# A change to a kernel

A Trainium2 kernel in raw Bass for eight cores. Each change is traced through the code before it is run; then its result is given, and at the end why.

## The inputs

From the reference program:

~~~python
kernel_name = 'mk_macaron_d1_jaxref_1024_391525'
def setup_inputs(seed: int = 0):
    np.random.seed(seed)
    _w = jnp.asarray
    def _L0_attn_setup():
        import jax, jax.numpy as jnp
        import numpy as np
        H = 16
        WIN = 256
        key = jax.random.key(seed)
        k1, k2, k3, k4 = jax.random.split(key, 4)
        B, N, C = (2, 4096, 1024)
        x = jax.random.normal(k1, (B, N, C), dtype=jnp.float32)
        w_qkv = jax.random.normal(k2, (C, 3 * C), dtype=jnp.float32) * 0.02
        w_proj = jax.random.normal(k3, (C, C), dtype=jnp.float32) * 0.02
        b_proj = jax.random.normal(k4, (C,), dtype=jnp.float32) * 0.02
        return {'x': x, 'w_qkv': w_qkv, 'w_proj': w_proj, 'b_proj': b_proj}
    _L0_attn_in = _L0_attn_setup()
    def _L0_ffn_setup():
        import jax, jax.numpy as jnp
        import numpy as np
        B, S, H, E = (4, 2048, 1024, 8)
        key = jax.random.key(seed)
        k1, k2, k3 = jax.random.split(key, 3)
        scale_w = 1.0 / np.sqrt(H)
        return {'x': jax.random.normal(k1, (B, S, H), dtype=jnp.float32), 'router_w': jax.random.normal(k2, (H, E), dtype=jnp.float32) * scale_w, 'router_b': jnp.zeros((E,), dtype=jnp.float32), 'expert_w': jax.random.normal(k3, (E, H, H), dtype=jnp.float32) * scale_w, 'expert_b': jnp.zeros((E, H), dtype=jnp.float32)}
    _L0_ffn_in = _L0_ffn_setup()
    _d = {
        "L0_attn_x": _L0_attn_in["x"],
        "L0_attn_w_qkv": _L0_attn_in["w_qkv"],
        "L0_attn_w_proj": _L0_attn_in["w_proj"],
        "L0_attn_b_proj": _L0_attn_in["b_proj"],
        "L0_ffn_router_w": _L0_ffn_in["router_w"],
        "L0_ffn_router_b": _L0_ffn_in["router_b"],
        "L0_ffn_expert_w": _L0_ffn_in["expert_w"],
        "L0_ffn_expert_b": _L0_ffn_in["expert_b"],
    }
    _x0 = _d["L0_attn_x"]
    _d["L0_attn_x"] = jax.random.normal(jax.random.fold_in(jax.random.key(seed), 1), (32, 2048, 1024), dtype=_x0.dtype)
    del _x0
    return _d
~~~

## The kernel

This version passes the check below. Parts that the changes do not touch are left out, as marked.

~~~python
import numpy as np
import concourse.bass as bass
import concourse.mybir as mybir
from concourse.bass_utils import run_bass_kernel_spmd
F32 = mybir.dt.float32
BF16 = mybir.dt.bfloat16
U32 = mybir.dt.uint32
I32 = mybir.dt.int32
AF = mybir.ActivationFunctionType
ALU = mybir.AluOpType
AX = mybir.AxisListType
B_TOT, S, DM = 32, 2048, 1024
H, DH = 16, 64
NCORE = 8
NSEQ = B_TOT // NCORE
NB = S // 128
NBLK = NSEQ * NB
KC = DM // 128
NE = 8
EPS = 1e-5
NT = NSEQ * S
BAT = 4
NBAT = NBLK // BAT
NPAGE = NBLK + NE - 1
FAR = 1.0e9
LAG = 3
TURN = 2
R_XA = 5
R_XNA = 12
U0, U1 = -20, 4 * NBLK + 28
def chunks_of(b):
    return [c for c in range(3) if 0 <= b % NB + c - 1 < NB]
def fill_units():
    out = []
    for u in range(U0, U1):
        g, j = (u + 12) // 8, (u + 12) % 8
        old = u - TURN
        if 0 <= old < 4 * NBLK:
# ... lines 39 to 41 left out
        for kind, at in (("t2", -17), ("t3", 12)):
# ... lines 43 to 53 left out
        for half, at in ((0, LAG + 4), (1, LAG + 5)):
# ... lines 55 to 57 left out
def by_dve(kind, which):
    return kind in ("proj", "lg", "rk", "t", "t2", "t3")
UNITS = fill_units()
PARTS = {p: i for i, p in enumerate(
    [(27, "P"), (28, "P"), (29, "P"), (29, "Y"), (30, "P"), (32, "P"), (33, "P"), (33, "Y"), (34, "P"), (34, "X"),
     (34, "Y"), (35, "P"), (36, "P"), (37, "P"), (37, "Y"), (38, "P"), (38, "X")])}
UNIT_AT = {(kind, which): i for i, (_, _, kind, which) in enumerate(UNITS)}
BY_ACT = [0]
BY_DVE = [0]
# ... lines 67 to 69 left out
STEP_UNITS = {(u, at): [] for u in range(U0, U1) for at in range(2)}
for _i, _x in enumerate(UNITS):
    STEP_UNITS[_x[0], _x[1]].append(_i)
NUNIT = 3
def unit_bank(i):
    return 5 + i % NUNIT
class Queue:
    def __init__(self, eng):
        self.e = eng
        self.seen = {}
    def wait_ge(self, sem, n):
        if n > self.seen.get(sem.name, 0):
            self.e.wait_ge(sem, n)
            self.seen[sem.name] = n
    def landed(self, sems, i):
        if i >= 0:
            self.wait_ge(sems[i % len(sems)], 16 * (i // len(sems) + 1))
    def landed_upto(self, sems, n):
        for j in range(len(sems)):
            done = len(range(j, n, len(sems)))
            self.wait_ge(sems[j], 16 * done)
class K:
    pass
def unit_done(q, k, kind, which):
    q.wait_ge(k.s_u, UNIT_AT[kind, which] + 1)
def unit_out(q, k, i):
    _, _, kind, which = UNITS[i]
    if by_dve(kind, which):
        q.wait_ge(k.s_ud, BY_DVE[i] + 1)
    else:
        q.wait_ge(k.s_ua, BY_ACT[i] + 1)
def const_layout():
    at, out = 0, {}
    for name, n in (("desc", BAT * NE), ("tri", 72), ("p128", 1), ("evec", NE), ("eps", 1), ("none", NPAGE), ("tok", 2 * NBLK),
                    ("ln2", 1), ("zero", 1)):
        out[name] = (at, at + n)
        at += n
    return out, at
CONST, NCONST = const_layout()
def build_nc():
    nc = bass.Bass("TRN2", target_bir_lowering=False)
    k = K()
    k.x_d = nc.dram_tensor("x", [NT, DM], F32, kind="ExternalInput").ap()
    k.y_d = nc.dram_tensor("y", [NT + 512, DM], F32, kind="ExternalOutput").ap()
    k.wqkv_d = nc.dram_tensor("wqkv", [128, KC, 3 * DM], F32, kind="ExternalInput").ap()
    k.wproj_d = nc.dram_tensor("wproj", [128, KC, DM], F32, kind="ExternalInput").ap()
    k.bproj_d = nc.dram_tensor("bproj", [1, DM], F32, kind="ExternalInput").ap()
    k.rw_d = nc.dram_tensor("rw", [128, KC, NE], F32, kind="ExternalInput").ap()
    k.rb_d = nc.dram_tensor("rb", [1, NE], F32, kind="ExternalInput").ap()
    k.ew_d = nc.dram_tensor("ew", [16, 128, NE, 512], F32, kind="ExternalInput").ap()
    k.eb_d = nc.dram_tensor("eb", [2, NE * 512], F32, kind="ExternalInput").ap()
    k.cf_d = nc.dram_tensor("cf", [128, NCONST], F32, kind="ExternalInput").ap()
    k.cb_d = nc.dram_tensor("cb", [128, 640], BF16, kind="ExternalInput").ap()
    k.xs_d = nc.dram_tensor("xs", [NPAGE * 128, DM], BF16, kind="ExternalOutput").ap()
    k.ys_d = nc.dram_tensor("ys", [NPAGE * 128, DM], BF16, kind="ExternalOutput").ap()
    k.x2_d = nc.dram_tensor("x2", [NT + 512, DM], BF16, kind="ExternalOutput").ap()
    k.meta_d = nc.dram_tensor("meta", [NPAGE * 128, 2], F32, kind="ExternalOutput").ap()
    k.wkc_d = nc.dram_tensor("wkc", [16, 128, NE * 512], BF16, kind="ExternalOutput").ap()
    k.ebc_d = nc.dram_tensor("ebc", [2, 128, NE * 512], BF16, kind="ExternalOutput").ap()
    held = []
    def sb(name, shape, dtype):
        t = nc.sbuf_tensor(name, shape, dtype)
        held.append(t)
        return t.__enter__()
    def drop(n):
        while len(held) > n:
            held.pop().__exit__(None, None, None)
    def sem(name):
        s = nc.semaphore(name)
        held.append(s)
        return s.__enter__()
    def sems(name, n):
        return [sem(f"{name}{i}") for i in range(n)]
    k.cf = sb("cf_sb", [128, NCONST], F32)
    k.cb = sb("cb_sb", [128, 640], BF16)
    k.rw = sb("rw_sb", [128, KC, NE], BF16)
    k.rb = sb("rb_sb", [128, NE], F32)
    k.bproj = sb("bproj_sb", [128, DM], BF16)
    k.slot = sb("slot", [128, 2, NBLK], U32)
    k.gate = sb("gate", [128, 2, NBLK], F32)
    k.tabcol = sb("tabcol", [128, 2], BF16)
# ... lines 151 to 154 left out
    k.inv = sb("inv", [128, 3, 2, 1], F32)
    k.nmi = sb("nmi", [128, 2, 2], F32)
# ... lines 157 to 175 left out
    k.lc = sb("lc", [128, NE], F32)
    k.nxt = sb("nxt", [128, 1], F32)
    k.te = sb("te", [128, NE], F32)
    k.tf = sb("tf", [128, 1], F32)
    k.nmin = sb("nmin", [128, 4, 4], F32)
    k.sums = sb("sums", [128, 4, 4], F32)
    k.rec = sb("rec", [128, 4, 4], F32)
    k.meta = sb("meta_sb", [128, NBLK, 2], F32)
    k.mz = sb("meta_zero", [128, 2 * NPAGE], F32)
    shared = len(held)
    k.wk = [[sb(f"wk{i}", [128, NE * 512], BF16) for i in range(16)], [None] * 16]
    k.eb = [[sb(f"eb{i}_sb", [128, NE * 512], BF16) for i in range(2)], [None] * 2]
    experts = len(held)
    k.xa = sb("xa", [128, R_XA, DM], F32)
    k.xna = sb("xna", [128, R_XNA, DM], BF16)
    k.xnaT = sb("xnaT", [128, 2, KC, 128], BF16)
    drop(experts)
    k.xpg = [sb("xpg", [128, 3, DM], BF16), None]
    k.xsT = [sb("xsT", [128, 2, KC, 128], BF16), None]
    k.yst = sb("yst", [128, 3, DM], BF16)
    drop(shared)
    k.ysg = sb("ysg", [128, 2, DM], BF16)
    k.xb = sb("xb", [128, 2, DM], F32)
    k.xn2 = sb("xn2", [128, 2, DM], BF16)
    k.xnT = sb("xnT", [128, 2, KC, 256], BF16)
    k.wv = sb("wv", [128, KC, DM], BF16)
    k.v = sb("vtok", [128, 8, DM], BF16)
    k.x1 = sb("x1", [128, 8, DM], BF16)
    k.xn3 = sb("xn3", [128, 8, DM], BF16)
    k.kT = sb("kT", [128, KC, 6 * 128], BF16)
    k.qT = sb("qT", [128, KC, 6 * 128], BF16)
    k.p = sb("p", [128, 4, 4 * 384], BF16)
    k.pT = sb("pT", [128, 4, 12, 128], BF16)
    k.wp = sb("wp", [128, KC, DM], BF16)
    k.aT = sb("aT", [128, 2, KC, 128], BF16)
    k.xn3T = sb("xn3T", [128, 2, KC, 128], BF16)
    k.wqk = sb("wqk", [128, KC, 2 * DM], BF16)
    drop(shared)
    for i in range(9):
        k.wk[1][i] = sb(f"wl{i}", [128, NE * 512], BF16)
    k.z = sb("z", [128, 3, DM], F32)
    sb("unused", [128, 2, DM], BF16)
    for i in range(9, 12):
        k.wk[1][i] = sb(f"wl{i}", [128, NE * 512], BF16)
    for i in range(2):
        k.eb[1][i] = sb(f"el{i}_sb", [128, NE * 512], BF16)
    k.x2g = sb("x2g", [128, 4, DM], BF16)
    k.yo = sb("yo", [128, 3, DM], F32)
    k.xsT[1] = sb("xlT", [128, 2, KC, 128], BF16)
    k.xpg[1] = sb("xlg", [128, 3, DM], BF16)
    k.mt = sb("mt", [128, NPAGE, 2], F32)
    k.me = sb("me", [128, NPAGE], F32)
    k.ix = sb("ix", [128, NPAGE], U32)
    sb("unused2", [128, 2048 - 16 * NPAGE], mybir.dt.uint8)
    for i in range(12, 16):
        k.wk[1][i] = sb(f"wl{i}", [128, NE * 512], BF16)
    drop(shared)
    ps = nc.psum_tensor("PS", [128, 4096], F32)
# ... lines 234 to 236 left out
    pt = nc.psum_tensor("PT", [128, 8192], BF16)
    held.append(pt)
    k.pt = pt.__enter__()
    k.s_c = sems("const", 5)
    k.s_eb = sems("expert_bias", 2)
    k.s_wk = sems("expert_w", 16)
    k.s_wl = sem("expert_w_again")
    k.s_el = sem("expert_bias_again")
    k.s_wb = sems("attn_w", 4)
    k.s_xa = sems("xa_in", R_XA)
    k.s_tp = sem("xa_turned")
    k.s_xe = sem("xa_T")
    k.s_sc = [sems("scatterA", R_XNA), sems("scatterC", 8)]
    k.s_xpg = sems("page_in", 3)
    k.s_pgT = sem("page_turned")
    k.s_pge = sem("page_evicted")
    k.s_ys = sems("ys_out", 3)
    k.s_tr = sem("table_turned")
    k.s_tab = sem("table_row")
    k.s_g = sems("ysg_in", 2)
    k.s_xb = sems("xb_in", 2)
    k.s_x2o = sems("x2_out", 8)
    k.s_mz = sem("meta_zero")
    k.s_mzo = sem("meta_cleared")
    k.s_ms = sems("meta_out", 8)
    k.s_mt = sems("meta_in", 3)
    k.s_wc = sem("expert_copy")
    k.s_x2g = sems("x2_gathered", 4)
    k.s_ix = sem("page_tokens")
    k.s_z = sem("x2_with_bias")
    k.s_y = sems("y_out", 3)
    k.s_mv = sems("ln_stats", 3)
    k.s_inv = sems("ln_inv", 3)
    k.s_xn = sems("ln_done", 3)
    k.s_lg = sem("logits")
    k.s_ls = sem("logits_shifted")
# ... lines 273 to 278 left out
    k.s_xl = sem("experts_done")
# ... lines 280 to 299 left out
    return nc
def bank(k, i, off=0, width=512):
    return k.ps[:, 512 * i + off:512 * i + off + width]
def cf(k, name, p=128):
    a, b = CONST[name]
    return k.cf[0:p, a:b]
def logit_cols(m):
    return 512 * (m % 2)
def rank_cols(m):
    return 512 * (2 + m % 2)
GROUPS = [(0, 8), (8, 40), (40, NPAGE)]
class ExpertOffsets:
    def __init__(self, eng):
        self.e = eng
        self.reg = eng.alloc_register("expert")
    def load(self, entry):
        self.e.reg_load(self.reg, entry)
        return self.e.snap(self.reg, min_val=0, max_val=(NE - 1) * 512)
    def give_back(self, v, aps):
        for ap in aps:
            self.e.free_register(bass.RegisterHandle(self.e.lower_ap(ap).regref, self.e.engine))
        self.e.free_register(self.e.lower_val(v * 2))
        self.e.free_register(v.val)
def tensor_program(q, k):
    t = q.e
    def logits(b, src, at):
        for kk in range(KC):
            i = t.matmul(k.ps[:, at:at + NE], src[:, kk, :], k.rw[:, kk, :], start=(kk == 0), stop=(kk == KC - 1))
        return i
    def ranks(m, at):
        q.wait_ge(k.s_oh, m + 1)
        oh = k.oh[:, m % 2, :, :]
        tri, ones = k.cb[:, 0:128], k.cb[:, 128:256]
        for j in range(BAT + 1):
            out = k.ps[:, at + NE * j:at + NE * (j + 1)]
            if j < BAT:
                i = t.matmul(out, tri, oh[:, j, :], start=True, stop=(j == 0))
            for a in range(j):
                i = t.matmul(out, ones, oh[:, a, :], start=(a == 0 and j == BAT), stop=(a == j - 1))
        return i
    def turn_page(n):
        c = n // NPAGE
        q.landed(k.s_xpg, n)
        q.wait_ge(k.s_pge, n - 1)
        for kk in range(KC):
            at = 1024 * (6 + n % 2) + 128 * kk
            m = t.transpose(k.pt[:, at:at + 128], k.xpg[c][:, n % 3, 128 * kk:128 * kk + 128], k.cb[:, 256:384])
        m.then_inc(k.s_pgT, 1)
    offsets = ExpertOffsets(t)
    def experts(c):
        q.wait_ge(k.s_te, c + 1)
        q.wait_ge(k.s_e, 16 * NBLK * c)
        t.matmul(k.ps[0:1, 0:128], k.tabcol[:, c:c + 1], k.cb[:, 256:384], start=True, stop=True).then_inc(k.s_tr, 1)
        q.wait_ge(k.s_tab, c + 1)
        v = offsets.load(k.tabrow[0:1, c, 0:1])
        turn_page(c * NPAGE)
        for i in range(NPAGE):
            n = c * NPAGE + i
            if i + 1 < NPAGE:
                turn_page(n + 1)
            if i == 0:
                for j in range(16 * (c == 0)):
                    q.wait_ge(k.s_wk[j], 16)
                if c:
                    q.wait_ge(k.s_wl, 256)
            q.wait_ge(k.s_pge, n + 1)
            q.wait_ge(k.s_bias, 2 * (n - 3) + 2)
            aps = [k.wk[c][j][:, bass.ds(v, 512)] for j in range(16)]
            ahead = None
            for kk in range(KC):
                for half in range(2):
                    m = t.matmul(bank(k, 2 * (n % 3) + half), k.xsT[c][:, n % 2, kk, :], aps[2 * kk + half],
                                 start=(kk == 0), stop=(kk == KC - 1))
                if kk == 3 and i + 1 < NPAGE:
                    ahead = offsets.load(k.tabrow[0:1, c, i + 1:i + 2])
            m.then_inc(k.s_xl, 1)
            offsets.give_back(v, aps)
            v = ahead
# ... lines 378 to 394 left out
        for at, n, j in runs:
# ... lines 396 to 407 left out
    def unit(i):
        _, _, kind, which = UNITS[i]
# ... lines 410 to 413 left out
        if kind == "t":
# ... lines 415 to 417 left out
            for j in range(n):
                at = 128 * (pair * n + j)
                m = t.transpose(k.pt[:, 1024 * out + 128 * j:1024 * out + 128 * j + 128], k.p[:, old % 4, at:at + 128], ident)
        elif kind == "t2":
            b = which[0]
            q.wait_ge(k.s_xn[1], b + 1)
            for j in range(KC):
                m = t.transpose(k.pt[:, 1024 * out + 128 * j:1024 * out + 128 * j + 128], k.xn2[:, b % 2, 128 * j:128 * j + 128], ident)
        elif kind == "t3":
            b = which[0]
            q.wait_ge(k.s_xn[2], b + 1)
            for j in range(KC):
                m = t.transpose(k.pt[:, 1024 * out + 128 * j:1024 * out + 128 * j + 128], k.xn3[:, b % 8, 128 * j:128 * j + 128], ident)
        elif kind == "lg":
            b = which[0]
            unit_out(q, k, UNIT_AT["t3", (b, 0)])
            m = logits(b, k.xn3T[:, b % 2, :, :], 512 * out)
        elif kind == "rk":
            m = ranks(which[0], 512 * out)
        elif kind == "qk":
            g, j = which
            f0 = 2 * (j // 2) + 8 * (j % 2)
            for blk in (2 * g, 2 * g + 1):
                unit_out(q, k, UNIT_AT["t2", (blk, 0)])
            q.landed(k.s_wb[j % 2:j % 2 + 1], 0)
            for a in range(2):
                for kk in range(KC):
                    m = t.matmul(bank(k, out, 256 * a, 256), k.wqk[:, kk, 128 * (f0 + a):128 * (f0 + a + 1)],
                                 k.xnT[:, g % 2, kk, :], start=(kk == 0), stop=(kk == KC - 1))
        elif kind == "v":
            b, half = which
            q.landed(k.s_wb[2:3], 0)
            for kk in range(KC):
                m = t.matmul(bank(k, out), k.xnT[:, b // 2 % 2, kk, 128 * (b % 2):128 * (b % 2) + 128],
                             k.wv[:, kk, 512 * half:512 * half + 512], start=(kk == 0), stop=(kk == KC - 1))
        else:
            b, half = which
            q.landed(k.s_wb[3:4], 0)
            q.wait_ge(k.s_at, 2 * b + 2)
            for kk in range(KC):
                m = t.matmul(bank(k, out), k.aT[:, b % 2, kk, :], k.wp[:, kk, 512 * half:512 * half + 512],
                             start=(kk == 0), stop=(kk == KC - 1))
        m.then_inc(k.s_u, 1)
    def pv(u):
# ... lines 462 to 477 left out
    def turn_xa(b):
        q.wait_ge(k.s_xn[0], b + 1)
        q.wait_ge(k.s_xe, b - 1)
        for kk in range(KC):
            at = 1024 * (4 + b % 2) + 128 * kk
            m = t.transpose(k.pt[:, at:at + 128], k.xna[:, b % R_XNA, 128 * kk:128 * kk + 128], k.cb[:, 256:384])
        m.then_inc(k.s_tp, 1)
    for b in range(NBLK + 5):
        if b >= 8 and b % 4 == 0:
# ... lines 487 to 491 left out
        if 1 <= b <= NBLK:
            q.wait_ge(k.s_xe, b)
            m, j = (b - 1) // BAT, (b - 1) % BAT
            if j == 0:
# ... lines 496 to 512 left out
def vector_program(q, k):
    v = q.e
    turn = [0]
    def stats(which, n, src, u=None):
        j = turn[0] = 1 - turn[0]
        v.bn_stats(k.mv6[:, j, 0:6], src[:, 0:512])
        v.bn_stats(k.mv6[:, j, 6:12], src[:, 512:1024])
        if u is not None:
            route_part(u, "Y")
        v.drain()
        q.wait_ge(k.s_inv[which] if which else k.s_xn[0], n - 1)
        v.bn_aggr(k.mva[:, which, n % 2, :], k.mv6[:, j, :]).then_inc(k.s_mv[which], 1)
    def norm(which, n, out, src):
        q.wait_ge(k.s_inv[which], n + 1)
        v.tensor_scalar(out, src, k.mva[:, which, n % 2, 0:1], k.inv[:, which, n % 2, :],
                        op0=ALU.subtract, op1=ALU.mult).then_inc(k.s_xn[which], 1)
    def route_reset():
        for x in (k.cnt, k.lim, k.cur, k.lc, k.nxt, k.te):
            v.memset(x[:, :], 0.0)
        v.drain()
    def bat(ap, n=BAT):
        p, f = ap.ap[0], ap.ap[-1]
        return bass.AP(ap.tensor, ap.offset, [list(p), [0, n], list(f)])
    def per(ap, n=NE):
        p, f = ap.ap[0], ap.ap[-1]
        return bass.AP(ap.tensor, ap.offset, [list(p), list(f), [0, n]])
# ... lines 539 to 606 left out
    def take_ranks(at):
        return v.tensor_tensor(k.rk[:, :, :], k.ps[:, at:at + (BAT + 1) * NE], bat(k.cnt[:, :], BAT + 1), op=ALU.add)
    def route1(m):
        for part in range(6):
            choose(m, part)
            if part < 5:
                v.drain()
    def route2(m):
        for part in range(13):
            place(m, part)
            if part < 12:
                v.drain()
    def route_part(u, where):
        for (r, at), part in PARTS.items():
            if at == where and (u - r) % 16 == 0 and 0 <= (u - r) // 16 < NBAT:
                m = NBAT + (u - r) // 16
                if part < 5:
                    choose(m, part + 1)
                else:
                    place(m, part - 4)
                return True
        return False
    def table(c):
        v.tensor_tensor(k.te[:, :], k.te[:, :], cf(k, "evec"), op=ALU.mult)
        v.drain()
        v.tensor_reduce(k.tf[:, :], k.te[:, :], axis=AX.X, op=ALU.add)
        v.drain()
        v.tensor_copy(k.tabcol[:, c:c + 1], k.tf[:, :]).then_inc(k.s_te, 1)
        q.wait_ge(k.s_tr, c + 1)
        v.tensor_copy(k.tabrow[0:1, c, :], k.ps[0:1, 0:128]).then_inc(k.s_tab, 1)
    offsets = ExpertOffsets(v)
    def bias(i):
        n = i
        at = offsets.load(k.tabrow[0:1, 0, i:i + 1])
        aps = [k.eb[0][half][:, bass.ds(at, 512)] for half in range(2)]
        q.wait_ge(k.s_xl, n + 1)
        q.landed(k.s_ys, n - 3)
        for half in range(2):
            v.tensor_tensor(k.yst[:, n % 3, 512 * half:512 * half + 512], bank(k, 2 * (n % 3) + half), aps[half],
                            op=ALU.add).then_inc(k.s_bias, 1)
        offsets.give_back(at, aps)
    def tokens(g):
        a, b = GROUPS[g]
        q.landed(k.s_mt[g:g + 1], 0)
        v.scalar_tensor_tensor(k.me[:, a:b], k.mt[:, a:b, 0], 0.5, cf(k, "none")[:, a:b], op0=ALU.is_le, op1=ALU.mult)
        v.drain()
        v.scalar_tensor_tensor(k.ix[:, a:b], k.mt[:, a:b, 0], -1.0, k.me[:, a:b], op0=ALU.add,
                               op1=ALU.add).then_inc(k.s_ix, 1)
    def gated_bias(i):
        at = offsets.load(k.tabrow[0:1, 1, i:i + 1])
        aps = [k.eb[1][half][:, bass.ds(at, 512)] for half in range(2)]
        q.landed(k.s_x2g, i)
        q.wait_ge(k.s_bias, 2 * (NPAGE + i - 3) + 2)
        for half in range(2):
            h = slice(512 * half, 512 * half + 512)
            m = v.scalar_tensor_tensor(k.z[:, i % 3, h], aps[half], k.mt[:, i, 1:2], k.x2g[:, i % 4, h],
                                       op0=ALU.mult, op1=ALU.add)
        m.then_inc(k.s_z, 1)
        offsets.give_back(at, aps)
    def finish(i):
        n = NPAGE + i
        q.wait_ge(k.s_xl, n + 1)
        q.wait_ge(k.s_z, i + 1)
        q.landed(k.s_y, i - 3)
        for half in range(2):
            h = slice(512 * half, 512 * half + 512)
            v.scalar_tensor_tensor(k.yo[:, i % 3, h], bank(k, 2 * (n % 3) + half), k.mt[:, i, 1:2], k.z[:, i % 3, h],
                                   op0=ALU.mult, op1=ALU.add).then_inc(k.s_bias, 1)
    def row_min(u, pair):
        w = 128 * len(chunks_of(u // 4))
        q.wait_ge(k.s_s, 2 * u + pair + 1)
        v.tensor_reduce(k.nmin[:, u % 4, 2 * pair:2 * pair + 2],
                        bass.AP(k.ps, 1024 * pair, [[4096, 128], [512, 2], [1, w]]),
                        axis=AX.X, op=ALU.min).then_inc(k.s_m, 1)
    def recip(u):
        q.wait_ge(k.s_e, 4 * u + 4)
        q.wait_ge(k.s_pn, u - 3)
        v.reciprocal(k.rec[:, u % 4, :], k.sums[:, u % 4, :]).then_inc(k.s_rc, 1)
        if route_part(u + 1, "P"):
            v.drain()
    def first_residual(b):
        q.landed(k.s_g, b)
        q.landed(k.s_xb, b)
        q.landed(k.s_x2o, b - 8)
        v.scalar_tensor_tensor(k.x1[:, b % 8, :], k.ysg[:, b % 2, :], k.gate[:, 0, b:b + 1], k.xb[:, b % 2, :],
                               op0=ALU.mult, op1=ALU.add).then_inc(k.s_x1, 1)
    def evict(i):
        _, _, kind, which = UNITS[i]
        src = bank(k, unit_bank(i))
# ... lines 696 to 714 left out
        elif kind == "lg":
            b = which[0]
            m, j = NBAT + b // BAT, b % BAT
            if j == 0:
                q.wait_ge(k.s_ex, m - 1)
            m = v.tensor_tensor(k.lg[:, m % 2, j, :], src[:, 0:NE], k.rb[:, :], op=ALU.add)
        elif kind == "rk":
            m = take_ranks(512 * unit_bank(i))
        else:
            b, half = which
            q.wait_ge(k.s_xbp, b + 1)
            x = k.x1[:, b % 8, 512 * half:512 * half + 512]
            m = v.tensor_tensor(x, x, src, op=ALU.add)
        m.then_inc(k.s_ud, 1)
    def evict_all(u, at, last):
        for i in STEP_UNITS[u, at]:
            kind, which = UNITS[i][2:]
            if by_dve(kind, which) and (kind == "proj") == last:
                evict(i)
    for i in range(5):
        q.landed(k.s_c[i:i + 1], 0)
    v.memset(k.mz[:, :], 0.0).then_inc(k.s_mz, 1)
    v.tensor_copy(k.meta[:, :, :], cf(k, "tok"))
    route_reset()
    for b in range(NBLK + 6):
        if b < NBLK:
            q.landed(k.s_xa, b)
            stats(0, b, k.xa[:, b % R_XA, :])
        if b >= 7 and b % 4 == 3:
            route1(b // 4 - 1)
        if b >= 9 and b % 4 == 1:
            route2(b // 4 - 2)
    v.drain()
    table(0)
    q.landed(k.s_eb[0:1], 0)
    q.landed(k.s_eb[1:2], 0)
    q.wait_ge(k.s_tab, 1)
    for i in range(NPAGE):
        bias(i)
    v.drain()
    route_reset()
    for u in range(U0, U1):
        if 0 <= u < 4 * NBLK:
            row_min(u, 0)
        evict_all(u, 0, False)
        if 0 <= u - 1 < 4 * NBLK:
            recip(u - 1)
        elif u > 4 * NBLK and route_part(u, "P"):
            v.drain()
        if u % 4 == 1:
            b = (u + 19) // 4
            if 0 <= b < NBLK:
                v.drain()
                stats(1, b, k.x1[:, b % 8, :], u)
            elif route_part(u, "Y"):
                v.drain()
        if u % 4 == 2:
            b = (u - 10) // 4
            route_part(u, "X")
            v.drain()
            if 0 <= b < NBLK:
                stats(2, b, k.x1[:, b % 8, :], u)
# ... lines 777 to 808 left out
def scalar_program(q, k):
    a = q.e
    def ln_inv(which, n):
        j = n % 2
        q.wait_ge(k.s_mv[which], n + 1)
        a.activation(k.lnv[:, which, j, :], k.mva[:, which, j, 1:2], AF.Ln, bias=cf(k, "eps"), scale=1.0)
        a.drain()
        q.wait_ge(k.s_xn[which], n - 1)
        a.activation(k.inv[:, which, j, :], k.lnv[:, which, j, :], AF.Exp, bias=cf(k, "zero"),
                     scale=-0.5).then_inc(k.s_inv[which], 1)
    def norm0(b):
        j = b % 2
        a.activation(k.nmi[:, j, 0:1], k.mva[:, 0, j, 0:1], AF.Copy, bias=0.0, scale=-1.0)
        a.drain()
        a.activation(k.nmi[:, j, 1:2], k.nmi[:, j, 0:1], AF.Copy, bias=0.0, scale=k.inv[:, 0, j, :])
        a.drain()
        q.landed(k.s_sc[0], b - R_XNA)
        a.activation(k.xna[:, b % R_XNA, :], k.xa[:, b % R_XA, :], AF.Identity, bias=k.nmi[:, j, 1:2],
                     scale=k.inv[:, 0, j, :]).then_inc(k.s_xn[0], 1)
    def router_exp(m):
        q.wait_ge(k.s_ls, m + 1)
        q.wait_ge(k.s_rt, m - 1)
        a.activation(k.ex[:, m % 2, :, :], k.lg[:, m % 2, :, :], AF.Exp, bias=cf(k, "ln2"), scale=1.0).then_inc(k.s_ex, 1)
    def store_ys(i):
        n = i
        q.wait_ge(k.s_bias, 2 * n + 2)
        a.dma_start(k.ys_d[128 * i:128 * i + 128, :], k.yst[:, n % 3, :]).then_inc(k.s_ys[n % 3], 16)
    def exp(u, h):
        w = 128 * len(chunks_of(u // 4))
        q.wait_ge(k.s_m, 2 * u + h // 2 + 1)
        if u >= 4:
            unit_done(q, k, "t", (u - 4, 1))
        a.activation(k.p[:, u % 4, w * h:w * (h + 1)], bank(k, h, 0, w), AF.Exp, bias=k.nmin[:, u % 4, h:h + 1],
                     scale=-1.0, accum_out=k.sums[:, u % 4, h:h + 1]).then_inc(k.s_e, 1)
    def evict(i):
        _, _, kind, which = UNITS[i]
        src = bank(k, unit_bank(i))
        q.wait_ge(k.s_u, i + 1)
        if kind == "v":
            b, half = which
            q.wait_ge(k.s_pv, 4 * (b - 6))
            m = a.copy(k.v[:, b % 8, 512 * half:512 * half + 512], src)
# ... lines 851 to 859 left out
    def evict_all(u, at):
        for i in STEP_UNITS[u, at]:
            if not by_dve(*UNITS[i][2:]):
                evict(i)
    def evict_page(n):
        q.wait_ge(k.s_pgT, n + 1)
        q.wait_ge(k.s_xl, n - 1)
        at = 1024 * (6 + n % 2)
        a.copy(k.xsT[n // NPAGE][:, n % 2, :, :], k.pt[:, at:at + 1024]).then_inc(k.s_pge, 1)
    def evict_pv(u):
        b, half = u // 4, u % 4 // 2
        q.wait_ge(k.s_pv, u + 1)
        if b >= 2:
            q.wait_ge(k.s_u, UNIT_AT[("proj", (b - 2, 1))] + 1)
        a.copy(k.aT[:, b % 2, 4 * half:4 * half + 4, :], bank(k, 4)).then_inc(k.s_at, 1)
    for i in range(5):
        q.landed(k.s_c[i:i + 1], 0)
    def evict_xa(b):
        q.wait_ge(k.s_tp, b + 1)
        q.wait_ge(k.s_lg, b - 1)
        at = 1024 * (4 + b % 2)
        a.copy(k.xnaT[:, b % 2, :, :], k.pt[:, at:at + 1024]).then_inc(k.s_xe, 1)
    for b in range(NBLK + 5):
        if b < NBLK:
            ln_inv(0, b)
            norm0(b)
        if 1 <= b <= NBLK:
            evict_xa(b - 1)
        if b >= 8 and b % 4 == 0:
            router_exp(b // 4 - 2)
    evict_page(0)
    for i in range(NPAGE):
        if i + 1 < NPAGE:
            evict_page(i + 1)
        store_ys(i)
    for u in range(U0, U1):
        if 0 <= u < 4 * NBLK:
            exp(u, 0)
            exp(u, 1)
        evict_all(u, 0)
        if 0 <= u < 4 * NBLK:
            exp(u, 2)
            exp(u, 3)
        if (u + 19) % 4 == 0 and 0 <= (u + 19) // 4 < NBLK:
# ... lines 904 to 913 left out
def gpsimd_program(q, k):
    p = q.e
    def expert_weights(j):
        p.dma_start(k.wk[0][j][:, :], k.ew_d[j]).then_inc(k.s_wk[j], 16)
    def expert_biases():
        for j in range(2):
            p.dma_start(k.eb[0][j][:, :], k.eb_d[j:j + 1, :].partition_broadcast(128)).then_inc(k.s_eb[j], 16)
    def scatter(c, b, src):
        p.indirect_dma_start(k.xs_d, bass.IndirectOffsetOnAxis(k.slot[:, c, b:b + 1], 0), src,
                             None).then_inc(k.s_sc[c][b % len(k.s_sc[c])], 16)
    def gather_ys(b):
        p.indirect_dma_start(k.ysg[:, b % 2, :], None, k.ys_d,
                             bass.IndirectOffsetOnAxis(k.slot[:, 0, b:b + 1], 0)).then_inc(k.s_g[b % 2], 16)
    def scatter_meta(b):
        p.indirect_dma_start(k.meta_d, bass.IndirectOffsetOnAxis(k.slot[:, 1, b:b + 1], 0), k.meta[:, b, :],
                             None).then_inc(k.s_ms[b % 8], 16)
    def gather_x2(i):
        q.wait_ge(k.s_ix, 1 + sum(a <= i for a, _ in GROUPS[1:]))
        q.wait_ge(k.s_z, i - 3)
        p.indirect_dma_start(k.x2g[:, i % 4, :], None, k.x2_d,
                             bass.IndirectOffsetOnAxis(k.ix[:, i:i + 1], 0)).then_inc(k.s_x2g[i % 4], 16)
    def scatter_y(i):
        q.wait_ge(k.s_bias, 2 * (NPAGE + i) + 2)
        p.indirect_dma_start(k.y_d, bass.IndirectOffsetOnAxis(k.ix[:, i:i + 1], 0), k.yo[:, i % 3, :],
                             None).then_inc(k.s_y[i % 3], 16)
    def norm_p(u):
        w = 128 * len(chunks_of(u // 4))
        q.wait_ge(k.s_rc, u + 1)
        for h in range(4):
            x = k.p[:, u % 4, w * h:w * (h + 1)]
            m = p.tensor_scalar(x, x, k.rec[:, u % 4, h:h + 1], 1.0, op0=ALU.mult, op1=ALU.mult)
        m.then_inc(k.s_pn, 1)
    def add_bproj(b):
        q.wait_ge(k.s_xn[1], b + 1)
        x = k.x1[:, b % 8, :]
        p.tensor_tensor(x, x, k.bproj[:, :], op=ALU.add).then_inc(k.s_xbp, 1)
    p.dma_start(k.rw[:, :, :], k.rw_d).then_inc(k.s_c[2], 16)
    p.dma_start(k.bproj[:, :], k.bproj_d[0:1, :].partition_broadcast(128)).then_inc(k.s_c[3], 16)
    expert_weights(0)
    for m in range(NBAT):
        if m + 1 < 16:
            expert_weights(m + 1)
        if m == 0:
            expert_biases()
        q.wait_ge(k.s_rt, m + 1)
        for b in range(BAT * m, BAT * (m + 1)):
            scatter(0, b, k.xna[:, b % R_XNA, :])
    q.landed_upto(k.s_sc[0], NBLK)
    q.wait_ge(k.s_lg, NBLK)
    q.wait_ge(k.s_xn[0], NBLK)
    q.wait_ge(k.s_xl, 24)
    p.dma_start(k.wqk[:, :, 0:DM], k.wqkv_d[:, :, 0:DM]).then_inc(k.s_wb[0], 16)
    q.wait_ge(k.s_xl, 44)
    p.dma_start(k.wqk[:, :, DM:2 * DM], k.wqkv_d[:, :, DM:2 * DM]).then_inc(k.s_wb[1], 16)
    q.wait_ge(k.s_xl, NPAGE)
    q.wait_ge(k.s_wc, 16 * 18)
    q.landed_upto(k.s_ys, NPAGE)
    for u in range(U0 - 8, U1):
        if 0 <= u - 1 < 4 * NBLK:
            norm_p(u - 1)
        if (u + 28) % 4 == 0 and 0 <= (u + 28) // 4 < NBLK:
            b = (u + 28) // 4
            q.wait_ge(k.s_x1, b - 1)
            gather_ys(b)
            if b == 1:
                p.dma_start(k.wv[:, :, :], k.wqkv_d[:, :, 2 * DM:3 * DM]).then_inc(k.s_wb[2], 16)
            if b == 2:
                p.dma_start(k.wp[:, :, :], k.wproj_d).then_inc(k.s_wb[3], 16)
        if (u + 17) % 4 == 0 and 0 <= (u + 17) // 4 < NBLK:
            add_bproj((u + 17) // 4)
        for i in range(BAT):
            if (u - 39 - i) % 16 == 0 and 0 <= (u - 39 - i) // 16 < NBAT:
                m = (u - 39 - i) // 16
                b = BAT * m + i
                q.wait_ge(k.s_rt, NBAT + m + 1)
                scatter(1, b, k.xn3[:, b % 8, :])
                q.wait_ge(k.s_mzo, 16)
                q.landed(k.s_ms, b - 8)
                scatter_meta(b)
    q.wait_ge(k.s_u, len(UNITS))
    q.landed_upto(k.s_sc[1], NBLK)
    q.landed_upto(k.s_x2o, NBLK)
    for i in range(NPAGE + 3):
        if i < NPAGE:
            gather_x2(i)
        if i >= 3:
            scatter_y(i - 3)
def sync_program(q, k):
    y = q.e
    def load_xa(b):
        q.wait_ge(k.s_xn[0], b - R_XA + 1)
        y.dma_start(k.xa[:, b % R_XA, :], k.x_d[128 * b:128 * b + 128, :]).then_inc(k.s_xa[b % R_XA], 16)
    def page(c, i):
        n = c * NPAGE + i
        q.wait_ge(k.s_pgT, n - 2)
        y.dma_start(k.xpg[c][:, n % 3, :], k.xs_d[128 * i:128 * i + 128, :]).then_inc(k.s_xpg[n % 3], 16)
    def weights_again(js):
        for j in js:
            y.dma_start(k.wk[1][j][:, :], k.wkc_d[j]).then_inc(k.s_wl, 16)
    def load_xb(b):
        q.wait_ge(k.s_x1, b - 1)
        y.dma_start(k.xb[:, b % 2, :], k.x_d[128 * b:128 * b + 128, :]).then_inc(k.s_xb[b % 2], 16)
    def store_x2(b):
        unit_out(q, k, UNIT_AT["proj", (b, 1)])
        y.dma_start(k.x2_d[128 * b:128 * b + 128, :], k.x1[:, b % 8, :]).then_inc(k.s_x2o[b % 8], 16)
    y.dma_start(k.cf[:, :], k.cf_d).then_inc(k.s_c[0], 16)
    y.dma_start(k.cb[:, :], k.cb_d).then_inc(k.s_c[1], 16)
    y.dma_start(k.rb[:, :], k.rb_d[0:1, :].partition_broadcast(128)).then_inc(k.s_c[4], 16)
    q.wait_ge(k.s_mz, 1)
    y.dma_start(k.meta_d.rearrange("(p a) c -> p (a c)", p=128), k.mz[:, :]).then_inc(k.s_mzo, 16)
    for b in range(NBLK):
        load_xa(b)
    q.landed_upto(k.s_sc[0], NBLK)
    for i in range(NPAGE):
        page(0, i)
        j = i // 3
        if i % 3 == 2 and j < 16:
            q.wait_ge(k.s_wk[j], 16)
            y.dma_start(k.wkc_d[j], k.wk[0][j][:, :]).then_inc(k.s_wc, 16)
        elif i % 3 == 2 and j < 18:
            q.wait_ge(k.s_eb[j - 16], 16)
            y.dma_start(k.ebc_d[j - 16], k.eb[0][j - 16][:, :]).then_inc(k.s_wc, 16)
    q.wait_ge(k.s_xl, NPAGE)
    q.landed_upto(k.s_ys, NPAGE)
    q.wait_ge(k.s_wc, 16 * 18)
    for u in range(U0 - 8, U1):
# ... lines 1040 to 1049 left out
        if u == 4 * NBLK - 6:
            unit_done(q, k, "t3", (NBLK - 5, 0))
            for b in range(NBLK - 8, NBLK - 4):
                q.landed(k.s_x2o, b)
            q.wait_ge(k.s_xn[2], NBLK - 4)
            weights_again((7,))
        if u == 4 * NBLK + 1:
# ... lines 1057 to 1061 left out
            for j in range(2):
                y.dma_start(k.eb[1][j][:, :], k.ebc_d[j]).then_inc(k.s_el, 16)
        if u == 4 * NBLK + 9:
            q.landed_upto(k.s_x2o, NBLK)
            q.wait_ge(k.s_xn[2], NBLK)
            weights_again((8,))
    q.wait_ge(k.s_u, len(UNITS))
    q.landed_upto(k.s_sc[1], NBLK)
    for i in range(3):
        page(1, i)
    q.landed_upto(k.s_x2o, NBLK)
    q.landed_upto(k.s_ms, NBLK)
    for g, (a, b) in enumerate(GROUPS):
        y.dma_start(k.mt[:, a:b, :],
                    k.meta_d[128 * a:128 * b, :].rearrange("(n p) c -> p n c", p=128)).then_inc(k.s_mt[g], 16)
    for i in range(3, NPAGE):
        page(1, i)
    q.landed_upto(k.s_y, NPAGE)
def _pm_kf(w):
    f = w.shape[1]
    return np.ascontiguousarray(w.reshape(KC, 128, f).transpose(1, 0, 2))
def _pm_ew(w):
    return np.ascontiguousarray(
        w.reshape(NE, KC, 128, 2, 512).transpose(1, 3, 2, 0, 4).reshape(16, 128, NE, 512))
def _consts():
    import ml_dtypes
    r = np.arange(128)
    cfa = np.zeros((128, NCONST), np.float32)
    def put(name, x):
        a, b = CONST[name]
        cfa[:, a:b] = x
    put("desc", np.tile(np.arange(NE, 0, -1), BAT)[None, :])
    tri = np.ones((NE + 1, NE))
    tri[:NE] = np.arange(NE)[:, None] > np.arange(NE)[None, :]
    put("tri", tri.reshape(1, -1))
    put("p128", 128.0 * r[:, None])
    put("evec", 512.0 * np.arange(NE)[None, :])
    put("eps", EPS)
    put("none", NT + 1 + r[:, None] + 128 * (np.arange(NPAGE)[None, :] % 4))
    tok = np.zeros((128, NBLK, 2))
    tok[:, :, 0] = r[:, None] + 128 * np.arange(NBLK)[None, :] + 1
# ... lines 1103 to 1132 left out
~~~

## The check

Each version is built for the chip and then run in the instruction-level simulator with its race detector on. The run must end, and the outputs must be finite and agree with the reference within bounds. A version can fail by a data race, a semaphore race, a deadlock, NaN or inf, wrong values, a read of memory that it has not written, or a refusal by the build. The simulator fills memory that was never written with NaN and refuses most reads of bytes that still belong to an earlier tile. The race detector takes semaphore waits and drains, with what follows from them, as order. Queue order serves between TensorE's matmuls and transposes, except in the row-tile case below; on another engine it does not order a compute instruction's write after an earlier compute instruction's read, whatever the distance. It also counts as data races, when nothing orders them, two engines on one PSUM bank and 32-partition quadrant, reads included; two matmuls from different row tiles of one tiling mode into one bank and quadrant; and two Pool instructions in which different Q7 cores both read or both write the same 16 partitions, the cores being counted from each operand's start partition. A wait on an engine's compute instruction covers its earlier compute instructions. Most reads of SBUF or PSUM bytes last written under another tensor's name are refused, padding included.

## Change 1, to the kernel above

~~~diff
--- before.py
+++ after.py
@@ -26,7 +26,7 @@
 LAG = 3
 TURN = 2
 R_XA = 5
-R_XNA = 12
+R_XNA = 4
 U0, U1 = -20, 4 * NBLK + 28
 def chunks_of(b):
     return [c for c in range(3) if 0 <= b % NB + c - 1 < NB]
@@ -124,6 +124,7 @@
     k.ys_d = nc.dram_tensor("ys", [NPAGE * 128, DM], BF16, kind="ExternalOutput").ap()
     k.x2_d = nc.dram_tensor("x2", [NT + 512, DM], BF16, kind="ExternalOutput").ap()
     k.meta_d = nc.dram_tensor("meta", [NPAGE * 128, 2], F32, kind="ExternalOutput").ap()
+    k.info_d = nc.dram_tensor("info", [NPAGE * 128, 4], F32, kind="ExternalOutput").ap()
     k.wkc_d = nc.dram_tensor("wkc", [16, 128, NE * 512], BF16, kind="ExternalOutput").ap()
     k.ebc_d = nc.dram_tensor("ebc", [2, 128, NE * 512], BF16, kind="ExternalOutput").ap()
     held = []
@@ -182,6 +183,7 @@
     k.rec = sb("rec", [128, 4, 4], F32)
     k.meta = sb("meta_sb", [128, NBLK, 2], F32)
     k.mz = sb("meta_zero", [128, 2 * NPAGE], F32)
+    k.info = sb("info_sb", [128, NBLK, 4], F32)
     shared = len(held)
     k.wk = [[sb(f"wk{i}", [128, NE * 512], BF16) for i in range(16)], [None] * 16]
     k.eb = [[sb(f"eb{i}_sb", [128, NE * 512], BF16) for i in range(2)], [None] * 2]
@@ -190,7 +192,10 @@
     k.xna = sb("xna", [128, R_XNA, DM], BF16)
     k.xnaT = sb("xnaT", [128, 2, KC, 128], BF16)
     drop(experts)
-    k.xpg = [sb("xpg", [128, 3, DM], BF16), None]
+    k.xg = sb("xg", [128, 3, DM], F32)
+    k.xpg = [sb("xpg", [128, 2, DM], BF16), None]
+    k.it = sb("it", [128, NPAGE, 4], F32)
+    k.ig = sb("ig", [128, NPAGE], U32)
     k.xsT = [sb("xsT", [128, 2, KC, 128], BF16), None]
     k.yst = sb("yst", [128, 3, DM], BF16)
     drop(shared)
@@ -246,8 +251,13 @@
     k.s_xa = sems("xa_in", R_XA)
     k.s_tp = sem("xa_turned")
     k.s_xe = sem("xa_T")
-    k.s_sc = [sems("scatterA", R_XNA), sems("scatterC", 8)]
+    k.s_sc = [sems("infoA", 4), sems("scatterC", 8)]
     k.s_xpg = sems("page_in", 3)
+    k.s_xg = sems("rows_gathered", 3)
+    k.s_xs = sem("rows_normed")
+    k.s_it = sems("info_in", 3)
+    k.s_ig = sem("row_tokens")
+    k.s_izo = sem("info_cleared")
     k.s_pgT = sem("page_turned")
     k.s_pge = sem("page_evicted")
     k.s_ys = sems("ys_out", 3)
@@ -339,11 +349,17 @@
         return i
     def turn_page(n):
         c = n // NPAGE
-        q.landed(k.s_xpg, n)
+        i = n % NPAGE
+        if c == 0:
+            q.wait_ge(k.s_xs, i + 1)
+            src = k.xpg[0][:, i % 2, :]
+        else:
+            q.landed(k.s_xpg, i)
+            src = k.xpg[1][:, i % 3, :]
         q.wait_ge(k.s_pge, n - 1)
         for kk in range(KC):
             at = 1024 * (6 + n % 2) + 128 * kk
-            m = t.transpose(k.pt[:, at:at + 128], k.xpg[c][:, n % 3, 128 * kk:128 * kk + 128], k.cb[:, 256:384])
+            m = t.transpose(k.pt[:, at:at + 128], src[:, 128 * kk:128 * kk + 128], k.cb[:, 256:384])
         m.then_inc(k.s_pgT, 1)
     offsets = ExpertOffsets(t)
     def experts(c):
@@ -652,6 +668,10 @@
         v.drain()
         v.scalar_tensor_tensor(k.ix[:, a:b], k.mt[:, a:b, 0], -1.0, k.me[:, a:b], op0=ALU.add,
                                op1=ALU.add).then_inc(k.s_ix, 1)
+    def row_tokens(g):
+        a, b = GROUPS[g]
+        q.landed(k.s_it[g:g + 1], 0)
+        v.tensor_scalar(k.ig[:, a:b], k.it[:, a:b, 0], -1.0, 0.0, op0=ALU.add, op1=ALU.max).then_inc(k.s_ig, 1)
     def gated_bias(i):
         at = offsets.load(k.tabrow[0:1, 1, i:i + 1])
         aps = [k.eb[1][half][:, bass.ds(at, 512)] for half in range(2)]
@@ -735,6 +755,9 @@
         q.landed(k.s_c[i:i + 1], 0)
     v.memset(k.mz[:, :], 0.0).then_inc(k.s_mz, 1)
     v.tensor_copy(k.meta[:, :, :], cf(k, "tok"))
+    v.memset(k.info[:, :, :], 0.0)
+    v.drain()
+    v.tensor_copy(k.info[:, :, 0], k.meta[:, :, 0]).then_inc(k.s_mz, 1)
     route_reset()
     for b in range(NBLK + 6):
         if b < NBLK:
@@ -749,6 +772,8 @@
     q.landed(k.s_eb[0:1], 0)
     q.landed(k.s_eb[1:2], 0)
     q.wait_ge(k.s_tab, 1)
+    for g in range(3):
+        row_tokens(g)
     for i in range(NPAGE):
         bias(i)
     v.drain()
@@ -820,10 +845,11 @@
         j = b % 2
         a.activation(k.nmi[:, j, 0:1], k.mva[:, 0, j, 0:1], AF.Copy, bias=0.0, scale=-1.0)
         a.drain()
-        a.activation(k.nmi[:, j, 1:2], k.nmi[:, j, 0:1], AF.Copy, bias=0.0, scale=k.inv[:, 0, j, :])
+        a.copy(k.info[:, b, 1:2], k.inv[:, 0, j, :])
+        a.activation(k.info[:, b, 2:3], k.nmi[:, j, 0:1], AF.Copy, bias=0.0, scale=k.inv[:, 0, j, :])
         a.drain()
-        q.landed(k.s_sc[0], b - R_XNA)
-        a.activation(k.xna[:, b % R_XNA, :], k.xa[:, b % R_XA, :], AF.Identity, bias=k.nmi[:, j, 1:2],
+        q.wait_ge(k.s_tp, b - R_XNA + 1)
+        a.activation(k.xna[:, b % R_XNA, :], k.xa[:, b % R_XA, :], AF.Identity, bias=k.info[:, b, 2:3],
                      scale=k.inv[:, 0, j, :]).then_inc(k.s_xn[0], 1)
     def router_exp(m):
         q.wait_ge(k.s_ls, m + 1)
@@ -887,10 +913,20 @@
             evict_xa(b - 1)
         if b >= 8 and b % 4 == 0:
             router_exp(b // 4 - 2)
+    def norm_page(i):
+        q.landed(k.s_it[sum(a <= i for a, _ in GROUPS) - 1:][:1], 0)
+        q.landed(k.s_xg, i)
+        q.wait_ge(k.s_pgT, i - 1)
+        a.activation(k.xpg[0][:, i % 2, :], k.xg[:, i % 3, :], AF.Identity, bias=k.it[:, i, 2:3],
+                     scale=k.it[:, i, 1:2]).then_inc(k.s_xs, 1)
+    norm_page(0)
+    norm_page(1)
     evict_page(0)
     for i in range(NPAGE):
         if i + 1 < NPAGE:
             evict_page(i + 1)
+        if i + 2 < NPAGE:
+            norm_page(i + 2)
         store_ys(i)
     for u in range(U0, U1):
         if 0 <= u < 4 * NBLK:
@@ -921,6 +957,14 @@
     def scatter(c, b, src):
         p.indirect_dma_start(k.xs_d, bass.IndirectOffsetOnAxis(k.slot[:, c, b:b + 1], 0), src,
                              None).then_inc(k.s_sc[c][b % len(k.s_sc[c])], 16)
+    def scatter_info(b):
+        p.indirect_dma_start(k.info_d, bass.IndirectOffsetOnAxis(k.slot[:, 0, b:b + 1], 0), k.info[:, b, :],
+                             None).then_inc(k.s_sc[0][b % 4], 16)
+    def gather_x(i):
+        q.wait_ge(k.s_ig, sum(a <= i for a, _ in GROUPS))
+        q.wait_ge(k.s_xs, i - 2)
+        p.indirect_dma_start(k.xg[:, i % 3, :], None, k.x_d,
+                             bass.IndirectOffsetOnAxis(k.ig[:, i:i + 1], 0)).then_inc(k.s_xg[i % 3], 16)
     def gather_ys(b):
         p.indirect_dma_start(k.ysg[:, b % 2, :], None, k.ys_d,
                              bass.IndirectOffsetOnAxis(k.slot[:, 0, b:b + 1], 0)).then_inc(k.s_g[b % 2], 16)
@@ -956,15 +1000,21 @@
         if m == 0:
             expert_biases()
         q.wait_ge(k.s_rt, m + 1)
+        if m == 0:
+            q.wait_ge(k.s_mz, 2)
+            q.wait_ge(k.s_izo, 32)
         for b in range(BAT * m, BAT * (m + 1)):
-            scatter(0, b, k.xna[:, b % R_XNA, :])
+            q.wait_ge(k.s_xn[0], b + 1)
+            scatter_info(b)
     q.landed_upto(k.s_sc[0], NBLK)
     q.wait_ge(k.s_lg, NBLK)
     q.wait_ge(k.s_xn[0], NBLK)
-    q.wait_ge(k.s_xl, 24)
-    p.dma_start(k.wqk[:, :, 0:DM], k.wqkv_d[:, :, 0:DM]).then_inc(k.s_wb[0], 16)
-    q.wait_ge(k.s_xl, 44)
-    p.dma_start(k.wqk[:, :, DM:2 * DM], k.wqkv_d[:, :, DM:2 * DM]).then_inc(k.s_wb[1], 16)
+    for i in range(NPAGE):
+        gather_x(i)
+        if i == 24:
+            p.dma_start(k.wqk[:, :, 0:DM], k.wqkv_d[:, :, 0:DM]).then_inc(k.s_wb[0], 16)
+        if i == 44:
+            p.dma_start(k.wqk[:, :, DM:2 * DM], k.wqkv_d[:, :, DM:2 * DM]).then_inc(k.s_wb[1], 16)
     q.wait_ge(k.s_xl, NPAGE)
     q.wait_ge(k.s_wc, 16 * 18)
     q.landed_upto(k.s_ys, NPAGE)
@@ -1003,10 +1053,9 @@
     def load_xa(b):
         q.wait_ge(k.s_xn[0], b - R_XA + 1)
         y.dma_start(k.xa[:, b % R_XA, :], k.x_d[128 * b:128 * b + 128, :]).then_inc(k.s_xa[b % R_XA], 16)
-    def page(c, i):
-        n = c * NPAGE + i
-        q.wait_ge(k.s_pgT, n - 2)
-        y.dma_start(k.xpg[c][:, n % 3, :], k.xs_d[128 * i:128 * i + 128, :]).then_inc(k.s_xpg[n % 3], 16)
+    def page(i):
+        q.wait_ge(k.s_pgT, NPAGE + i - 2)
+        y.dma_start(k.xpg[1][:, i % 3, :], k.xs_d[128 * i:128 * i + 128, :]).then_inc(k.s_xpg[i % 3], 16)
     def weights_again(js):
         for j in js:
             y.dma_start(k.wk[1][j][:, :], k.wkc_d[j]).then_inc(k.s_wl, 16)
@@ -1021,11 +1070,18 @@
     y.dma_start(k.rb[:, :], k.rb_d[0:1, :].partition_broadcast(128)).then_inc(k.s_c[4], 16)
     q.wait_ge(k.s_mz, 1)
     y.dma_start(k.meta_d.rearrange("(p a) c -> p (a c)", p=128), k.mz[:, :]).then_inc(k.s_mzo, 16)
+    zero = k.info_d.rearrange("(p a) c -> p (a c)", p=128)
+    for half in range(2):
+        y.dma_start(zero[:, 2 * NPAGE * half:2 * NPAGE * (half + 1)], k.mz[:, :]).then_inc(k.s_izo, 16)
     for b in range(NBLK):
         load_xa(b)
     q.landed_upto(k.s_sc[0], NBLK)
+    q.wait_ge(k.s_xe, NBLK)
+    for g, (a, b) in enumerate(GROUPS):
+        y.dma_start(k.it[:, a:b, :],
+                    k.info_d[128 * a:128 * b, :].rearrange("(n p) c -> p n c", p=128)).then_inc(k.s_it[g], 16)
     for i in range(NPAGE):
-        page(0, i)
+        q.wait_ge(k.s_xl, i - 2)
         j = i // 3
         if i % 3 == 2 and j < 16:
             q.wait_ge(k.s_wk[j], 16)
@@ -1068,14 +1124,14 @@
     q.wait_ge(k.s_u, len(UNITS))
     q.landed_upto(k.s_sc[1], NBLK)
     for i in range(3):
-        page(1, i)
+        page(i)
     q.landed_upto(k.s_x2o, NBLK)
     q.landed_upto(k.s_ms, NBLK)
     for g, (a, b) in enumerate(GROUPS):
         y.dma_start(k.mt[:, a:b, :],
                     k.meta_d[128 * a:128 * b, :].rearrange("(n p) c -> p n c", p=128)).then_inc(k.s_mt[g], 16)
     for i in range(3, NPAGE):
-        page(1, i)
+        page(i)
     q.landed_upto(k.s_y, NPAGE)
 def _pm_kf(w):
     f = w.shape[1]
~~~

### Trace

1. The diff, hunk by hunk.
- `R_XNA` 12 to 4: xna shrinks from 24 to 8 KiB per partition.
- New DRAM `info` [71*128, 4] (NBLK = 64, NPAGE = 71).
- New SBUF `info_sb`, 64*16 = 1024 bytes, before `shared`.
- Page-phase layout: new `xg` (3 x 4 KiB), `xpg` with 2 slots, `it` (1136 bytes), `ig` (284 bytes), then `xsT`, `yst`.
- Semaphores `infoA`, `s_xg`, `s_xs`, `s_it`, `s_ig`, `s_izo`.
- PE `turn_page`: c = 0 waits `s_xs` and uses slot i % 2; c = 1 waits `s_xpg` by i.
- DVE: `row_tokens`, the fill of `info`, a second `s_mz` increment.
- ACT: `norm0` writes `info` columns 1 and 2; xna reuse waits `s_tp`; `norm_page` is added.
- Pool: `scatter_info`, `gather_x`; the wqk loads move into the gather loop.
- SP: clears `info_d`, loads `it`, drops the first-pass page loads.

2. Info fill. `v.memset(k.info[:, :, :], 0.0)`, drain, then `tensor_copy(k.info[:, :, 0], k.meta[:, :, 0])`. The drain also covers the copy that wrote meta. ACT writes columns 1:3 of block 0 after `s_mv[0]` >= 1, raised by a later DVE instruction, so the memset precedes it. All four columns are written before any scatter.

3. Do the two `s_mz` increments confuse SP's wait for 1? Both come from DVE in order; the first is the mz memset, and SP needs only that. Pool waits for 2. The clearing of `info_d`: a row of (p a) holds 71*4 = 284 floats, two halves of 142, and mz is 142 wide. Pool waits for `s_izo` 32, both full completions, before scattering. That closes.

4. `norm0`. nmi column 0 is written, drained, then `a.copy(k.info[:, b, 1:2], k.inv...)` and the product, drained, then the Identity. inv comes from the preceding Exp, and the first drain lies between. xna slot b % 4: `s_tp` >= b-3 means `turn_xa(b-4)` is finished, and the transpose is now xna's only reader. Block 4 waits for 1; block 63 waits for 60. Pool's `s_xn[0]` >= b+1 covers ACT's earlier info writes. Closed.

5. Chain of tokens. SP loads `it` after all `infoA` scatters have landed and `s_xe` >= 64. DVE `row_tokens(g)` waits for `s_it[g]`, and subtracts 1 with a floor of 0, so empty slots gather row 0 with scale 0. Pool waits `s_ig` >= 1 for i = 0..7, 2 for 8..39, 3 from 40. Indices stay inside `x_d`.

6. Rings and liveness. xg slot i % 3: `gather_x(3)` waits `s_xs` >= 1, which is `norm_page(0)`. xpg slot i % 2: `norm_page(2)` waits `s_pgT` >= 1, which is `turn_page(0)`. ACT does norm 0, norm 1, evict 0, evict 1, norm 2, store 0; PE turns page 1 before experts on page 0. At page 70 `norm_page` is skipped and `evict_page(70)` has been done. No cycle appears. The second pass counts `s_xpg` by i on both sides, and `page(0)` waits for `s_pgT` 69. Consistent.

7. The page-phase buffers replace xa (144 to 164 KiB above the `shared` base), xna (164 to 172) and xnaT (172 to 176); wk and eb take 0 to 144. `it` is loaded after `s_xe` >= 64, hence after ACT's norms, which follow the DVE statistics through `s_mv`. `gather_x` waits for `s_xn[0]` 64. xsT is written after `s_it` has been waited for on ACT, and yst after `s_xl`. The overlap with the previous phase is closed.

8. Space. The first phase falls to 144+32 = 176 KiB, and the attention phase stays at 192 KiB above the base. The base grows by 1024 bytes. Part of the shared list is left out, so the total cannot be formed; growth is small.

9. Does anything from the next phase arrive during the pages? It does: wqk. Its offset in the attention list: ysg 4, xb 8, xn2 4, xnT 8 (24); wv, v, x1, xn3 64 (88); kT, qT, p, pT 48 (136); wp 16 (152); aT, xn3T 8 (160). So wqk spans 160 to 192 KiB. The last phase agrees: wl12..15 also begin at 160, after the padding `unused2`.

10. The old page phase was xpg 6, xsT 4, yst 6 from 144, ending exactly at 160, so early wqk loads touched only dead xa, xna and xnaT. New layout: xg 144 to 156, xpg 156 to 160, `it` from 160 KiB for 1136 bytes, `ig` the next 284 bytes (to about 161.39), xsT about 161.39 to 165.39, yst about 165.39 to 171.39. All four lie inside wqk.

11. Which bytes does the first load write? `k.wqk[:, :, 0:DM]` is the first 2 KiB of every 4 KiB: 160 to 162, 164 to 166, 168 to 170, and so on. The first piece covers all of `it` and `ig` plus the start of xsT; the next two hit xsT and yst. The second load, at i = 44, fills 162 to 164, 166 to 168 and 170 to 172, which also hit xsT and yst.

12. Do waits hold the first load back? At i = 24 Pool has waited for `s_ig` >= 2 and `s_xs` >= 22. It issues `gather_x(24)`, which takes offsets from `k.ig[:, 24:25]`, and then the wqk DMA with no wait between. The Trainium skill's DMA page says that two DMAs through the same engine are not ordered and that the completion semaphore is the order available.

13. Other parties against that write: DVE's `row_tokens(2)` write of ig columns 40:71, covered only by `s_ig` 3; ACT's `norm_page(22)` onward, reading `k.it[:, i, 1:3]`; ACT's `evict_page` writes and PE's matmul reads of xsT; DVE `bias` writes and ACT's store reads of yst. Nothing makes these wait for `s_wb[0]`, and Pool does not wait for `s_xl` 71 before the load. The removed waits for 24 and 44 would not have covered them either.

14. Consequences. The first conflict is at the wqk write itself, against the ig and page-buffer accesses no wait orders. Afterwards gathers 25 to 70 take ig bytes, and norms read `it`, that have become wqk data; such a read could be refused as another tensor's bytes.

15. Weighing. Handshakes, rings and index ranges hold. The overlap of the wqk load with live `it`, `ig`, `xsT` and `yst` holds on every schedule. The unordered write comes before the refused read that it causes, so a data race is the forecast, with the read of another tile's bytes as the second possibility.

Verdict before the run: it fails with a data race (chance of passing: 4 in 100).

### Result

The version failed with a data race.

~~~text
RaceCondition: Single-core race (core 0)
WRITE(wqk) without proper synchronization with prior op READ(xsT) which is PE instruction #1727, but this WRITE is only synchronized with PE instructions through #1721. The current op is SDMA packets on SWDGE queue 0 (qPoolDynamic) engines 0,1,2,3,4,5,6,7,8,9,10,11,12,13,14,15 (#109 on engine 0).
Prior Instruction I-2731 :  PE Matmult out=[dt.float32@PS_set+1536:[[4096, 128], [1, 512]]] in=[dt.bfloat16@wk5_set:R[PE_tmp_2729][[4096, 128], [1, 512]], dt.bfloat16@xsT_set+1280:[[2048, 128], [1, 128]]] start_tensor_calc=False stop_tensor_calc=False tile_size=(128, 128) tile_position=(0, 0) 
Current Instruction I-43899 :  PL DMACopy out=[dt.bfloat16@wqk_set:[[16384, 128], [2048, 8], [1, 1024]]] in=[dt.float32@wqkv_set:[[3072, 1024], [1, 1], [1, 1024]]] queue=qPoolDynamic mode=Copy oob_is_err=True cce_op=AluOpType.bypass single_packet=False ant_dge_precooked=False  update:S[attn_w0]+=16
~~~

## Trying a fix

Steps 10 to 13 found this fault. WRITE(wqk), I-43899, is the first load, issued at i = 24; READ(xsT), PE instruction #1727, is an expert matmul after #1721, the last PE instruction ordered before the load. The loads must follow every page-phase use of the overlapping bytes.

~~~diff
--- before.py
+++ after.py
@@ -1012,11 +1012,9 @@
     for i in range(NPAGE):
         gather_x(i)
-        if i == 24:
-            p.dma_start(k.wqk[:, :, 0:DM], k.wqkv_d[:, :, 0:DM]).then_inc(k.s_wb[0], 16)
-        if i == 44:
-            p.dma_start(k.wqk[:, :, DM:2 * DM], k.wqkv_d[:, :, DM:2 * DM]).then_inc(k.s_wb[1], 16)
     q.wait_ge(k.s_xl, NPAGE)
     q.wait_ge(k.s_wc, 16 * 18)
     q.landed_upto(k.s_ys, NPAGE)
+    p.dma_start(k.wqk[:, :, 0:DM], k.wqkv_d[:, :, 0:DM]).then_inc(k.s_wb[0], 16)
+    p.dma_start(k.wqk[:, :, DM:2 * DM], k.wqkv_d[:, :, DM:2 * DM]).then_inc(k.s_wb[1], 16)
     for u in range(U0 - 8, U1):
         if 0 <= u - 1 < 4 * NBLK:
~~~

`s_xl` at 71 orders the expert reads of `xsT` and, through `s_xs` and the page turns, the norms' reads of `it` and the gathers' reads of `ig`. The landed `s_ys` stores release `yst`. Each `s_wb` semaphore still gains 16, no buffer grows, and the loads wait for nothing that needs them. What remains is a hidden fault in the second pass or in a left-out line, which seems less likely than a pass. Chance of passing: 88 in 100.

The patched version passed the check.

The run confirms the repair on the simulator with its race detector, not on a chip: no second fault showed. The patch cures the fault, by order alone. It gives up the overlap of both `wqk` loads with the pages, more than the layout asks for: the pieces for `kk` 3 to 7, at 172 to 192 KiB, touch no page buffer. The two moved loads were not tested apart.

## Why change 1 failed

The rule is the check's: between a DMA and another engine's accesses, only waits, drains and what follows from them give order. Before the change it was the layout that protected these early loads, not the waits for 24 and 44, since the page buffers ended where `wqk` begins. A chip would be harmed: by the code's layout the weights overwrite `it`, `ig` and `xsT` still in use.

The trace in hindsight. Steps 9 to 12 decided it: the byte layout put `it`, `ig`, `xsT` and `yst` inside `wqk`, with no wait before the load. Step 13 named the reported pair, "PE's matmul reads of xsT".

A false claim stands in step 13: that the write of `row_tokens(2)` is "covered only by `s_ig` 3". Before `norm_page(21)`, ACT runs `store_ys(18)`, which waits for `s_bias` >= 38. Those additions follow `row_tokens(2)` on DVE, so `s_xs` >= 22 already orders that write. The conflict over `ig` in step 14 rests on the gathers' reads instead.

The damage to later gathers and norms was not shown by the run, which stopped at the race. The reads of `wqk` data as `ig` or `it` that step 14 foresees cannot occur in the patched version, where both loads follow the last use of `ig` and `it` in the pages.

To carry over. When buffers of one phase grow in a layout reused by overlapping address, add up their new end in bytes and compare it with the start of any later-phase tensor loaded early; where they now overlap, either move the buffers apart or order the load after every use of each new occupant, by waits or by what follows from them.
